# A change to a kernel

A Trainium2 kernel in raw Bass. Each change is traced through the code before it is run; then its result is given, and at the end why.

## The inputs

From the reference program:

~~~python
kernel_name = 'mk_conv_preact_d4_conv_nhwc768_r4_c496a2'
~~~

The reference program's inputs, by name, type and shape:

~~~text
x: float32 [16, 14, 14, 192]
L0_conv_Wx: float32 [576, 192]
L0_conv_bx: float32 [576]
L0_conv_Wh: float32 [576, 192]
L0_conv_bh: float32 [576]
L0_conv_Wp: float32 [192, 192]
L1_conv_qkv_w: float32 [192, 576]
L1_conv_qkv_b: float32 [576]
L1_conv_proj_w: float32 [192, 192]
L1_conv_proj_b: float32 [192]
L1_conv_rel_pos_h: float32 [31, 16]
L1_conv_rel_pos_w: float32 [31, 16]
L2_conv_gate_w: float32 [8, 192]
L2_conv_fc1_w: float32 [8, 512, 192]
L2_conv_fc1_b: float32 [8, 512]
L2_conv_fc2_w: float32 [8, 192, 512]
L2_conv_fc2_b: float32 [8, 192]
L2_conv_w1_w: float32 [512, 192]
L2_conv_w1_b: float32 [512]
L2_conv_w3_w: float32 [512, 192]
L2_conv_w3_b: float32 [512]
L2_conv_w2_w: float32 [192, 512]
L2_conv_w2_b: float32 [192]
L3_conv_qkv_w: float32 [576, 192]
L3_conv_qkv_b: float32 [576]
L3_conv_proj_w: float32 [192, 192]
L3_conv_proj_b: float32 [192]
L3_conv_rel_pos_h: float32 [27, 16]
L3_conv_rel_pos_w: float32 [27, 16]
~~~

## The kernel

This version passes the check below. Parts that the changes do not touch are left out, as marked.

~~~python
import numpy as np
import concourse.bass as bass
from concourse import mybir
from contextlib import ExitStack
f32, f32r = mybir.dt.float32, mybir.dt.float32r
bf16, fp16 = mybir.dt.bfloat16, mybir.dt.float16
ALU = mybir.AluOpType
ACT = mybir.ActivationFunctionType
AXIS = mybir.AxisListType
B, H, W, C = 16, 14, 14, 192
T = H * W
N = B * T
CP, CB = 96, 2
HEADS, HD = 12, 16
PAIRS = HEADS // 2
# ... lines 16 to 18 left out
TB = 2 * T
NT = N // TB
TH = T // 2
# ... lines 22 to 24 left out
class Scope:
# ... lines 26 to 37 left out
    def ps(self, name, banks=1):
        return self.stack.enter_context(self.nc.psum_tensor(f"{self.tag}_{name}", [128, banks, 512], f32))
# ... lines 40 to 42 left out
class GroupNorm:
    CHUNK = 4
    def __init__(self, s, x, xh, xl, place=None, in_psum=None, moments=None, taken=None, avg=None, loads=True):
# ... lines 46 to 60 left out
        else:
            bufs, at = {}, 0
            for n, shape in shapes.items():
                size = int(np.prod(shape[1:]))
                dims = {f"d{k}": d for k, d in enumerate(shape[1:])}
# ... lines 66 to 203 left out
class Moments:
# ... lines 205 to 207 left out
    def tile(self, dve, x, n, added):
        dve.wait_ge(added, 2 * n + 2)
        for b in (2 * n, 2 * n + 1):
            for k, width in enumerate(self.widths):
                dve.bn_stats(self.stats[:width, k, b, :], x(k, slice(b * T, (b + 1) * T))).then_inc(self.chan, 1)
        dve.wait_ge(self.chan, 4 * n + 4)
        for b in (2 * n, 2 * n + 1):
            for k, width in enumerate(self.widths):
# ... lines 216 to 220 left out
def product3(pe, out, wh, wl, xh, xl, start=True, stop=True, blocks=CB):
    terms = [(w, x, k) for k in range(blocks) for w, x in ((wh, xh), (wl, xh), (wh, xl))]
    for n, (w, x, k) in enumerate(terms):
        last = pe.matmul(out, w(k), x(k), start=start and n == 0, stop=stop and n == len(terms) - 1)
    return last
def gru_inputs(nc, x_in, group_avg, x_sb, xh, xl, wx_dram, gates_in, cand_in, ahead):
    ROWS_X = CP + 2
    with Scope(nc, "gi") as s:
# ... lines 229 to 232 left out
        ps = s.ps("ps", 4)
# ... lines 234 to 244 left out
        with nc.Block() as block:
# ... lines 246 to 262 left out
            def _(pe):
# ... lines 264 to 266 left out
                for n in range(NT):
                    norm.await_images(pe, 2 * n + 2)
                    cols = slice(n * TB, (n + 1) * TB)
                    for j in range(6):
                        i = n * 6 + j
                        if i >= 4:
                            old, gate = divmod(i - 4, 6)
# ... lines 274 to 284 left out
            def _(act):
                def middle(g):
                    n, j = divmod(g, 4)
                    act.wait_ge(r1, g + 1)
                    act.activation(part(n, j, 1), view(rest[:, g % 3, :]), ACT.Copy).then_inc(p1, 1)
                def tile(n):
                    for j in range(4):
                        g = n * 4 + j
                        act.wait_ge(summed, n * 6 + j + 1)
                        act.activation(part(n, j, 0), view(ps[:, (n * 6 + j) % 4, :TB]), ACT.Copy, scale=HSCALE).then_inc(p0, 1)
# ... lines 295 to 318 left out
def gru(nc, gates_in, cand_in, state, w, bhn, ident32, wo_dram, wo, ahead):
    with Scope(nc, "gru") as s:
# ... lines 321 to 349 left out
        with nc.Block() as block:
            @block.vector
            def _(dve):
# ... lines 353 to 365 left out
                link(dve.tensor_reduce(most[:, :], whole(w[:, :, :, :, :]), AXIS.X, ALU.max))
                link(dve.tensor_reduce(least[:, :], whole(w[:, :, :, :, :]), AXIS.X, ALU.min))
# ... lines 368 to 370 left out
                dve.tensor_reduce(most_all[:, :], ps_r[0:1, 0, :128], AXIS.X, ALU.max).then_inc(all_ready, 1)
# ... lines 372 to 480 left out
            def _(act):
                act.wait_ge(scale_ready, 2)
                act.activation(wp[:, 0], w[:, 0], ACT.Copy, scale=scale[:, 0:1]).then_inc(first_high, 1)
                act.activation(wp[:, 2], w[:, 1], ACT.Copy, scale=scale[:, 0:1]).then_inc(second_high, 1)
# ... lines 485 to 492 left out
def gru_out(nc, state, wo, x_sb, x_dram, stored, moments, w_raw, w_parts, xh):
    PARTS = 3
    with Scope(nc, "go") as s:
# ... lines 496 to 498 left out
        ps = s.ps("ps", 4)
# ... lines 500 to 506 left out
        with nc.Block() as block:
# ... lines 508 to 513 left out
            def _(act):
                for n in range(NT):
# ... lines 516 to 518 left out
                    act.activation(part(sh, n), whole(n), ACT.Copy).then_inc(high, 1)
                    if n == 3:
                        act.activation(wh[:, :, :, :], w_raw[0][:, :, :, :], ACT.Copy).then_inc(w_high, 1)
                    if n == 5:
                        act.activation(wvh[:, :, :], w_raw[1][:, :, :], ACT.Copy).then_inc(w_high, 1)
# ... lines 524 to 557 left out
def gru_layer(nc, ins, x_in, y_out, x_sb, x_stored, moments, ahead):
    with Scope(nc, "l0") as s:
# ... lines 560 to 568 left out
        with Scope(nc, "l0s") as s2:
            state = s2.sb("state", [128, T + 1, 2, B])
            wo = [s2.sb(n, [128, 2, CB, CP], f32r) for n in ("wo_high", "wo_low")]
            raw = [s2.sb("wqk_raw", [128, QUADS, CB, 128]), s2.sb("wv_raw", [128, CB, C])]
# ... lines 573 to 595 left out
QUADS = HEADS // 4
# ... lines 597 to 599 left out
AT_W = AT_REL + 2 * 28 * 56
AT_WO = AT_W + 2 * (QUADS * CB * 128 + CB * C)
AT_Q = AT_WO + 2 * QUADS * C
# ... lines 603 to 610 left out
class Ahead:
# ... lines 612 to 614 left out
    def place(self, at, *shape, dt=f32):
        self.count += 1
        return self.nc.alloc_sbuf_tensor_at(f"{self.tag}_ahead_{self.count}", [128, *shape], dt, offset=self.base + 4 * at)
    def weights(self):
        at, parts = AT_W, []
        for dims in ((QUADS, CB, 128), (CB, C), (QUADS, CB, CP)):
            for part in range(2):
                parts.append(self.place(at, *dims, dt=f32r))
                at += int(np.prod(dims))
# ... lines 624 to 632 stand in the diff
    LOADS, SLOTS = 3, 6
    PARTS = 4
    EACH = B // PARTS
    with Scope(nc, tag) as s:
        arena = Arena(nc, s, f"{tag}_arena", ATTENTION)
        padded = ahead.get("xh") if ahead else None
        xh, xl = arena.place(0, CB, N, dt=f32r) if padded is None else padded, arena.place(2 * N, CB, N, dt=f32r)
        probs = [arena.place(at, 2, TB) for at in (0, 2 * TB, 4 * TB, 6 * TB, AT_W, AT_W + 2 * TB)]
        rel_tiles = [arena.place(at, N, dt=f32r) for at in (2 * N, N)]
# ... lines 642 to 648 left out
        w_raw, at = [], AT_QKB
        for dims in ((QUADS, CB, 128), (CB, C), (28, 56), (QUADS, CB, CP)):
            w_raw.append(arena.place(at, *dims))
            at += int(np.prod(dims))
        pick_raw = arena.place(at, QUADS, 128)[:2 * HEADS]
        xy = arena.place(AT_QKA, CB, N)
        at, tail = AT_Q, []
        for part in range(3):
            tail.append(arena.place(at, 3 if part else 2, QUADS, TB, dt=f32r if part else f32))
            at += (3 if part else 2) * QUADS * TB
# ... lines 659 to 661 left out
        at = AT_W
        w_split = []
        for dims in ((QUADS, CB, 128), (CB, C), (QUADS, CB, CP)):
            if dims == (QUADS, CB, CP):
# ... lines 666 to 675 left out
        pick = s.sb("pick", [2 * HEADS, QUADS, 128], f32r)
        sums = s.sb("sums", [TH, 32])
        rec_parts = s.sb("rec_parts", [TH, 2, 32], f32r)
        mt, unit = s.sb("mt", [128, 2, 4], f32r), s.sb("unit", [128, TH], f32r)
        ps = s.ps("ps", 8)
# ... lines 681 to 694 left out
        qk_stored, rel_stored = [s.sem(f"qk{n}_stored") for n in range(QUADS)], s.sem("rel_stored")
        quarter_in = [s.sem(f"quarter{n}_in") for n in range(PARTS)]
        s_summed, max_ready = s.sem("s_summed"), s.sem("max_ready")
        t_summed, p_ready = s.sem("t_summed"), s.sem("p_ready")
        o_summed, even_kept, odd_kept, sums_stored = (s.sem(n) for n in "o_summed even_kept odd_kept sums_stored".split())
# ... lines 700 to 704 left out
        def qk_of(quad):
            return (qk_a, qk_b, qk_a)[quad]
        def rel_tile(r):
            quad, j = divmod(r, REL)
            return (rel_h0, rel_w0)[j // 7] if quad == 0 else rel_tiles[j // 7]
        def rel_out(r, low):
            tile, n = rel_tile(r)[low:low + 56, :], 2 * (r % 7)
            if r % REL < 7:
                return tile.rearrange("p (b h w) -> p h b w", b=B, h=H)[:, n:n + 2, :, :]
            return tile.rearrange("p (b h w) -> p w b h", b=B, h=H)[:, n:n + 2, :, :]
        def rel_bank(r):
            return REL0_BANK + r % 2 if r < REL else R_BANK
        def rel_sums(r):
            return ps[:56, rel_bank(r), :448].rearrange("p (u b w) -> p u b w", u=2, b=B)
        def kept_rows(g):
# ... lines 720 to 726 stand in the diff
                if j % 4 == 3:
                    item(NT + j // 4)
        def last_order(item, value):
            for n in range(2 * NT - 3):
                item(NT + 3 + n)
                if n < 8:
                    for i in range(EARLY_V + 2 * n, EARLY_V + 2 * n + 2):
                        value(i)
        with nc.Block() as block:
            @block.sync
            def _(sp):
# ... lines 738 to 764 left out
                def store_qk(quad, half, terms=range(5)):
                    sp.wait_ge(item_low, NT * quad + 4 * half + 4)
                    cols = slice(half * N // 2, (half + 1) * N // 2)
                    for n in terms:
                        rows, term, part = ((slice(0, 128), 0, 0), (slice(0, 64), 1, 1), (slice(64, 128), 1, 0),
                                            (slice(0, 64), 2, 0), (slice(64, 128), 2, 1))[n]
                        sp.dma_start(qk_dram[quad, rows, term, cols].bitcast(f32), qk_of(quad)[rows, part, cols].bitcast(f32)).then_inc(qk_stored[quad], 16)
                def store_rel(quad, which):
                    sp.wait_ge(rel_low, REL * quad + 7 * which + 7)
                    for part in range(2):
                        sp.dma_start(rel_dram[quad, :, 2 * part + which, :].bitcast(f32),
                                     rel_tile(REL * quad + 7 * which)[64 * part:64 * part + 56, :].bitcast(f32)).then_inc(rel_stored, 16)
                def load(p, part, piece):
                    quad, at = divmod(p, 2)
                    cols = slice(part * EACH * T, (part + 1) * EACH * T)
                    if piece == 0:
                        if p == 0:
                            sp.wait_ge(filled, 2)
                        else:
                            sp.wait_ge(t_summed, B * (p - 1) + EACH * (part + 1))
                        sp.wait_ge(qk_stored[quad], 160)
                    if piece == (0 if p == 0 else 2):
                        sp.wait_ge(rel_stored, 64 * (quad + 1))
                    if p == 0 and piece == 2:
                        sp.wait_ge(q_padded, 1)
                    qk = qk_dram[quad].rearrange("(a g h r) c n -> a g r c h n", a=2, g=2, h=2)[:, at].rearrange("a r c h n -> a (r c) h n")
                    rel = rel_dram[quad].rearrange("(g h r) c n -> g r c h n", g=2, h=2)[at].rearrange("r c h n -> (r c) h n")
                    dst, row, src = ((q, Q_ROWS, qk[0]), (k, Q_ROWS, qk[1]), (q, REL_ROWS, rel))[piece]
                    rows = src.shape[0]
                    sp.dma_start(dst[row:row + rows, :, cols].bitcast(f32), src[:, :, cols].bitcast(f32)).then_inc(quarter_in[part], 16)
                def store_sums(h):
                    p, half = divmod(h, 2)
                    sp.wait_ge(even_kept, 4 * (h + 1))
                    sp.wait_ge(odd_kept, 4 * (h + 1))
                    cols = slice(half * N // 2, (half + 1) * N // 2)
                    for head in range(2):
                        row = 64 * (p % 2) + 32 * head + HD
                        sp.dma_start(sums_dram[p, half, head:head + 1, :], o_quad[p // 2][row:row + 1, cols]).then_inc(sums_stored, 16)
# ... lines 803 to 807 left out
                def store_reciprocals(h):
                    p, half = divmod(h, 2)
                    sp.wait_ge(rec_low, h + 1)
                    sp.dma_start(rec_dram[half, :, 2 * p:2 * p + 2, :].rearrange("a h (c n) -> (h c) a n", n=32).bitcast(f32),
                                 rec_parts[:, :, :].bitcast(f32)).then_inc(rec_stored, 16)
                def load_spread(half):
                    sp.wait_ge(rec_stored, 16 * (2 * PAIRS - 1 + half))
                    cols = slice(half * N // 2, (half + 1) * N // 2)
                    sp.dma_start(spread[:, cols].bitcast(f32), rec_dram[half].rearrange("a h n -> (a h) n").bitcast(f32)).then_inc(spread_in[half], 16)
                def main_step(i):
                    p, b = divmod(i, B)
                    part, piece = divmod(b - EACH - 1, EACH)
                    if i < IMAGES and p + 1 < PAIRS and part >= 0 and piece < LOADS:
# ... lines 821 to 833 stand in the diff
                        cols = slice(n * TB, (n + 1) * TB)
                        sp.dma_start(xy[:CP, :, cols], x_in[:, :, cols]).then_inc(x_in_again, 16)
                    if i >= 12 and i % 8 == 4:
# ... lines 837 to 844 stand in the diff
                store_rel(0, 1)
                if x_stored is not None:
                    sp.wait_ge(x_stored, 16 * NT)
# ... lines 848 to 856 stand in the diff
                sp.wait_ge(t_summed, IMAGES)
                load_spread(0)
                store_reciprocals(2 * PAIRS - 1)
                load_spread(1)
                for place, source in extra:
                    sp.dma_start(place, source).then_inc(extra_in, 16)
                for m in range(NT):
                    sp.wait_ge(added, 2 * m + 2)
# ... lines 865 to 869 left out
            def _(pool):
# ... lines 871 to 876 left out
                for head in range(2):
                    pool.tensor_copy(k[:, head, :].rearrange("p (b t) -> p b t", b=B),
# ... lines 879 to 885 left out
                pool.wait_ge(rel_stored, 64)
                pool.memset(q[CP:, :, :].bitcast(f32), 0.0).then_inc(q_padded, 1)
                pool.wait_ge(q_padded, 1)
                def split_reciprocals(h):
                    pool.wait_ge(rec_ready, h + 1)
                    if h:
                        pool.wait_ge(rec_stored, 16 * h)
                    pool.tensor_copy(rec_parts[:, 0, :], sums[:, :]).then_inc(rec_high, 1)
                    pool.wait_ge(rec_high, h + 1)
                    pool.tensor_tensor(rec_parts[:, 1, :], sums[:, :], rec_parts[:, 0, :].bitcast(f32), ALU.subtract).then_inc(rec_low, 1)
                pool.wait_ge(item_summed, QUADS * NT)
# ... lines 897 to 906 stand in the diff
                    if n >= 3:
                        pool.wait_ge(y_summed, 2 * n - 4)
                    pool.tensor_tensor(ol[:, n % 3, :, :], hn[:, n % 2, :, :], oh[:, n % 3, :, :].bitcast(f32), ALU.subtract).then_inc(ol_ready, 1)
            @block.tensor
            def _(pe):
                def item(c):
                    quad, n = divmod(c, NT)
                    cols = slice(n * TB, (n + 1) * TB)
                    if quad == 0:
# ... lines 916 to 918 left out
                    for b in range(CB):
                        pe.matmul(ps[:, c % 4, :TB], wh[:, quad, b, :], xh[:, b, cols], start=b == 0, stop=False)
                        pe.matmul(ps[:, c % 4, :TB], wl[:, quad, b, :], xh[:, b, cols], start=False, stop=False)
                        last = pe.matmul(ps[:, c % 4, :TB], wh[:CP, quad, b, :], xl[:CP, b, cols], start=False, stop=b == CB - 1)
# ... lines 923 to 933 left out
                def rel(r):
                    quad, j = divmod(r, REL)
                    if r < REL:
                        if r >= 2:
                            pe.wait_ge(rel_low, r - 1)
                    else:
                        pe.wait_ge(rel_low, r)
                    high, low = (qk_of(quad)[:, part, :].rearrange("p (b h w) -> p h w b", b=B, h=H) for part in range(2))
                    for u in range(2):
                        n = 2 * j + u
                        def line(x):
                            return x[:, n, :, :].rearrange("p w b -> p b w") if n < H else x[:, :, n - H, :].rearrange("p h b -> p b h")
                        out = ps[:56, rel_bank(r), u * 224:u * 224 + 224]
                        pe.matmul(out, rh[:, n, :], line(high), start=True, stop=False)
                        pe.matmul(out, rl[:, n, :], line(high), start=False, stop=False)
                        last = pe.matmul(out, rh[:, n, :], line(low), start=False, stop=True)
                    last.then_inc(rel_summed, 1)
                def logits_by_query(g):
                    p, b = divmod(g, B)
                    if b % EACH == 0:
                        pe.wait_ge(quarter_in[b // EACH], 16 * LOADS * (p + 1))
                    if g >= 1:
                        pe.wait_ge(max_ready, g)
                    keys = slice(b * T, (b + 1) * T)
                    for head in range(2):
                        for half in range(2):
                            queries = slice(b * T + half * TH, b * T + (half + 1) * TH)
                            last = pe.matmul(ps[:TH, S_BANK + head, half * T:half * T + T], q[:, head, queries], k[:, head, keys],
                                             start=True, stop=True)
                    last.then_inc(s_summed, 1)
                def logits_by_key(g):
                    b = g % B
                    if g >= 2:
                        pe.wait_ge(p_ready, g - 1)
                    queries = slice(b * T, (b + 1) * T)
                    both = unit[:TH, :].rearrange("p (a t) -> p a t", a=1).to_broadcast([TH, 2, TH])
                    for head in range(2):
                        bank = ps[:TH, T_BANK + 2 * (g % 2) + head, :TB]
                        for half in range(2):
                            keys = slice(b * T + half * TH, b * T + (half + 1) * TH)
                            pe.matmul(bank[:, half * T:half * T + T], k[:, head, keys], q[:, head, queries],
                                      start=half == 0, stop=False, skip_group_check=True)
                    pe.wait_ge(max_ready, g + 1)
                    for head in range(2):
                        bank = ps[:TH, T_BANK + 2 * (g % 2) + head, :TB].rearrange("p (k t) -> p k t", k=2)
                        for half in range(2):
                            n = 2 * head + half
# ... lines 981 to 999 stand in the diff
                    norm.tensor(pe, mean_sums, var_sums)
                else:
                    norm.tensor_given(pe, mean_sums, var_sums, source_sums)
                if not w_ahead:
                    pe.wait_ge(w_low, 1)
                    pe.wait_ge(wv_low, 1)
                if padded is None:
                    pe.wait_ge(row_ready, 1)
# ... lines 1008 to 1010 left out
                        for i in range(4 * n, 4 * n + 4):
                            value(i)
                pe.wait_ge(item_low, NT)
                pe.wait_ge(rl_ready, 1)
                first_order(rel, item)
                last_order(item, value)
                pe.wait_ge(item_low, QUADS * NT)
                pe.wait_ge(v_ready, 2 * B)
# ... lines 1019 to 1033 stand in the diff
                def spread_tile(n):
                    if n % (NT // 2) == 0:
                        pe.wait_ge(spread_in[n // (NT // 2)], 16)
                    if n >= 1:
                        pe.wait_ge(hn_ready, QUADS * n)
                    for c in range(QUADS):
                        last = pe.matmul(ps[:, c, :TB], pick[:, c, :], spread[:, n * TB:(n + 1) * TB], start=True, stop=True)
                    last.then_inc(spread_summed, 1)
                spread_tile(0)
                spread_tile(1)
                for n in range(NT):
# ... lines 1045 to 1049 left out
                    for m in range(CB):
                        product3(pe, ps[:CP, 4 + 2 * (n % 2) + m, :TB], lambda c: woh[:, c, m, :], lambda c: wol[:, c, m, :],
                                 lambda c: oh[:, n % 3, c, :], lambda c: ol[:, n % 3, c, :], blocks=QUADS).then_inc(y_summed, 1)
            @block.scalar
            def _(act):
                def item(c):
                    quad, n = divmod(c, NT)
# ... lines 1057 to 1062 left out
                    if c == 2 * NT:
                        act.wait_ge(rel_summed, REL)
                        act.wait_ge(qk_stored[0], 160)
                    if c == 0:
                        act.wait_ge(weights_in, 16 if w_ahead else 48)
                    act.wait_ge(item_summed, c + 1)
                    act.activation(qk_of(quad)[:, 0, n * TB:(n + 1) * TB], ps[:, c % 4, :TB], ACT.Copy, scale=signs[:, 0:1]).then_inc(item_high, 1)
                def value(i):
                    act.wait_ge(v_summed, i + 1)
                    act.activation(v[:TH, i, :, :HD], ps[:TH, V_BANK + i % 2, :C].rearrange("p (h d) -> p h d", h=HEADS), ACT.Copy).then_inc(v_ready, 1)
                def rel(r):
                    if r == 0:
# ... lines 1075 to 1082 stand in the diff
                    item(n)
                    if n < 4:
                        for i in range(4 * n, 4 * n + 4):
                            value(i)
                def constants():
                    act.wait_ge(const_in, 16)
                    act.activation(unit[:TH, :], ident[:TH, :], ACT.Copy).then_inc(ident_ready, 1)
                    act.wait_ge(pick_in, 16)
                    act.activation(pick[:, :, :], pick_raw[:, :, :], ACT.Copy).then_inc(pick_ready, 1)
                if ahead is None:
                    constants()
                norm.scalar(act, var_sums, lambda n: first_items(n - 1) if n >= 1 else None)
                first_items(NT - 1)
                if ahead is not None:
# ... lines 1097 to 1119 stand in the diff
                        act.wait_ge(y_summed, 2 * n - 4)
                    act.activation(oh[:, n % 3, :, :], hn[:, n % 2, :, :], ACT.Copy).then_inc(oh_ready, 1)
            @block.vector
            def _(dve):
                def item(c):
                    quad, n = divmod(c, NT)
                    if c == NT and len(w_ahead) < 6:
                        dve.wait_ge(wo_low, 1)
                    if c == 0 and w_ahead:
                        dve.wait_ge(weights_in, 16)
                    dve.wait_ge(item_high, c + 1)
                    tile = qk_of(quad)
                    cols = slice(n * TB, (n + 1) * TB)
                    dve.scalar_tensor_tensor(tile[:, 1, cols], ps[:, c % 4, :TB], signs[:, 0:1], tile[:, 0, cols].bitcast(f32),
                                             ALU.mult, ALU.subtract).then_inc(item_low, 1)
# ... lines 1135 to 1145 stand in the diff
                if given is None:
                    norm.statistics(dve, mean_sums)
                else:
                    norm.spread_of_groups(dve, mean_sums, source_sums)
                if not w_ahead:
                    dve.wait_ge(weights_in, 48)
                    split(dve, w_raw[0][:, :, :, :], wh[:, :, :, :], wl[:, :, :, :], w_high, w_low, 0)
                    split(dve, w_raw[1][:, :, :], wvh[:, :, :], wvl[:, :, :], wv_high, wv_low, 0)
                norm.normalize(dve, alone=True, between=lambda b: item(b // 2 - 2) if b >= 4 and b % 2 == 0 and b < B else None)
                item(NT - 2)
                item(NT - 1)
# ... lines 1157 to 1181 stand in the diff
                        dve.tensor_tensor(hn[:, n % 2, c, :], ps[:, c, :TB], o_quad[c][:, n * TB:(n + 1) * TB], ALU.mult).then_inc(hn_ready, 1)
                divide(0)
                divide(1)
                dve.wait_ge(x_in_again, 16 * NT)
                for n in range(NT):
                    if n + 2 < NT:
                        divide(n + 2)
                    for m in range(CB):
# ... lines 1190 to 1199 left out
def route(nc, ins, x_dram, arena, rows_dram, logits, ident, packed, w13, w2s, wh, wl, w2h, w2l, moments, averages, choices):
    CHUNK, SLOTS = 4, 4
# ... lines 1202 to 1204 left out
    rows = arena.place(2 * N + 4 * T, SLOTS, 2, 128)
    with Scope(nc, "ro") as s:
# ... lines 1207 to 1212 left out
        ps = s.ps("ps", 4)
# ... lines 1214 to 1225 left out
        stored = [s.sem(f"stored{n}") for n in range(SLOTS)]
# ... lines 1227 to 1231 left out
        with nc.Block() as block:
            @block.sync
            def _(sp):
                sp.dma_start(g[:, :, :], ins["gate128"]).then_inc(const_in, 16)
                sp.dma_start(ident[:, :], ins["ident128"]).then_inc(const_in, 16)
                for n, loaded in enumerate(x_in):
# ... lines 1238 to 1243 left out
                for i in range(HALVES):
# ... lines 1245 to 1248 left out
                    sp.dma_start(rows_dram[i * TH:(i + 1) * TH].rearrange("t (k c) -> t k c", k=2),
                                 rows[:TH, i % SLOTS, :, :]).then_inc(stored[i % SLOTS], 16)
# ... lines 1251 to 1253 left out
                for slot in range(SLOTS):
                    sp.wait_ge(stored[slot], 16 * HALVES // SLOTS)
# ... lines 1256 to 1306 left out
            def _(act):
# ... lines 1308 to 1312 left out
                for b in range(B + 2):
                    if b == 9:
                        act.wait_ge(ahead_in, 32)
                        act.activation(wh[:, :, :, :], w13[:, :, :, :], ACT.Copy).then_inc(high_ready, 1)
                    if b == 11:
                        act.activation(w2h[:, :, :], w2s[:, :, :], ACT.Copy).then_inc(high_ready, 1)
# ... lines 1319 to 1324 left out
                    if b >= 2:
                        i = 2 * (b - 2)
                        act.wait_ge(turned, i + 1)
                        if i >= SLOTS:
                            act.wait_ge(stored[i % SLOTS], 16 * (i // SLOTS))
                        act.activation(logits[:TH, i, :], ps[:TH, i % 4, 128:152], ACT.Copy).then_inc(even_rows, 1)
                        act.activation(rows[:TH, i % SLOTS, :, :], ps[:TH, i % 4, :304].rearrange("p (k c) -> p k c", k=2)[:, :, :128],
                                       ACT.Copy).then_inc(even_rows, 1)
            @block.vector
            def _(dve):
# ... lines 1335 to 1363 left out
                for b in range(B + 3):
# ... lines 1365 to 1378 left out
                    if b >= 3:
# ... lines 1380 to 1382 left out
                        if i >= SLOTS:
                            dve.wait_ge(stored[i % SLOTS], 16 * (i // SLOTS))
                        dve.tensor_copy(rows[:TH, i % SLOTS, :, :],
# ... lines 1386 to 1393 left out
def mixture(nc, ins, x_dram, y_dram, arena, rows_dram, picked_dram, logits, ident, packed, wh, wl, w2h, w2l, moments, ahead, choices):
    GATHERS, OUTS, LAG = 6, 4, 5
# ... lines 1396 to 1403 left out
    at = AT_SHARED
# ... lines 1405 to 1411 left out
    for dims in ((QUADS, CB, 128), (CB, C), (QUADS, CB, CP)):
# ... lines 1413 to 1418 left out
    with Scope(nc, "mx") as s:
# ... lines 1420 to 1434 left out
        over_steps, before = s.sb("over_steps", [128, E, 25]), s.sb("before", [128, E, E])
# ... lines 1436 to 1439 left out
        at = 0
# ... lines 1441 to 1445 left out
        ps = s.ps("ps", 8)
# ... lines 1447 to 1467 left out
        def down_of(t):
            return ((m, slice(at, at + width), width) for m, (at, width) in enumerate(CHUNKS))
        with nc.Block() as block:
            @block.sync
            def _(sp):
# ... lines 1473 to 1477 left out
                for t in range(NT):
# ... lines 1479 to 1481 left out
                    for k, (at, width) in enumerate(CHUNKS):
# ... lines 1483 to 1498 left out
                    if t >= 1:
                        sp.wait_ge(y_ready, 2 * t)
                        for k, (at, width) in enumerate(CHUNKS):
                            sp.dma_start(y_dram[at:at + width, (t - 1) * TB:t * TB], yx[:width, (t - 1) % 3, k, :]).then_inc(stored[(t - 1) % 3], 16)
                sp.wait_ge(y_ready, 2 * NT)
                for k, (at, width) in enumerate(CHUNKS):
# ... lines 1505 to 1511 left out
                for n in range(NT):
                    sp.wait_ge(yg_ready, GATHERS * (n + 1))
                    for k, (at, width) in enumerate(CHUNKS):
# ... lines 1515 to 1518 left out
                for n in range(HALVES // GROUP):
# ... lines 1520 to 1525 left out
                    if n >= 2:
                        sp.wait_ge(added, 2 * (n - 1))
                        for k, (at, width) in enumerate(CHUNKS):
# ... lines 1529 to 1531 left out
                for k, (at, width) in enumerate(CHUNKS):
# ... lines 1533 to 1537 left out
            def _(pool):
# ... lines 1539 to 1562 left out
                for n in range(BLOCKS + LAG):
                    if n < BLOCKS:
                        gather(n)
                    if n >= LAG:
                        b = n - LAG
# ... lines 1568 to 1570 left out
                for n, (whole, high, low) in enumerate(zip(l3_raw, l3_parts[0::2], l3_parts[1::2])):
# ... lines 1572 to 1574 left out
            def _(pe):
# ... lines 1576 to 1685 left out
                for n in range(NT):
                    pe.wait_ge(gates_kept, n + 1)
                    for j in range(GROUP):
# ... lines 1689 to 1692 left out
                        for k, (at, width) in enumerate(CHUNKS):
# ... lines 1694 to 1697 left out
                        for k, (at, width) in enumerate(CHUNKS):
# ... lines 1699 to 1703 left out
            def _(act):
                def round_expert(e):
# ... lines 1706 to 1708 left out
                    act.activation(experts[:, e, HIGH0:], raw[e][:, LOW0:RAW], ACT.Copy).then_inc(w_high, 1)
                    act.activation(tmp[64:128, :2 * F], raw[e][64:128, :2 * F], ACT.Copy).then_inc(w_high, 1)
                    act.activation(experts[:64, e, :2 * F], raw[e][:64, :2 * F], ACT.Copy).then_inc(w_low, 1)
                act.wait_ge(m_diff, 1)
                act.activation(e2[:TH, :], den[:TH, :], ACT.Exp).then_inc(e2_ready, 1)
                act.wait_ge(small_in, 48)
                for i in range(4 * NT + 1):
# ... lines 1716 to 1720 left out
                    if i >= 1:
# ... lines 1722 to 1726 left out
                        act.activation(hh[:, t % 2, f, :], h32[:, j % 2, :], ACT.Copy).then_inc(hh_ready, 1)
# ... lines 1728 to 1730 left out
                def high(b):
# ... lines 1732 to 1734 left out
                    act.activation(bh[:, b % 2, :], ps_x[:, b % 2, :], ACT.Copy).then_inc(bh_ready, 1)
                high(0)
                for n in range(BLOCKS + 2):
# ... lines 1738 to 1744 left out
                    if 1 <= n <= BLOCKS:
# ... lines 1746 to 1749 left out
                        act.activation(hgh[:, b % 2, :], ps_h[:, b % 2, :], ACT.Copy).then_inc(hgh_ready, 1)
                    if n >= 2:
# ... lines 1752 to 1755 left out
                        act.activation(yl[:, b % 2, :], ps_y[:, b % 2, :C], ACT.Copy).then_inc(yl_ready, 1)
                def keep_gates(n):
                    act.wait_ge(gates_turned, n + 1)
                    act.activation(gate_cols[:3 * E, n, :], ps[:3 * E, 4 + n % 4, :TB], ACT.Copy).then_inc(gates_kept, 1)
# ... lines 1760 to 1762 left out
                for whole, high in zip(l3_raw, l3_parts[0::2]):
                    act.activation(high, whole, ACT.Copy).then_inc(l3_high, 1)
                for i in range(HALVES):
# ... lines 1766 to 1769 left out
                    act.activation(ym[:TH, n % 2, j, :], y1[:TH, n % 3, j, :], ACT.Copy, scale=w1[:TH, i:i + 1]).then_inc(scaled, 1)
            @block.vector
            def _(dve):
# ... lines 1773 to 1780 left out
                def largest(values, m, pick):
                    link(dve.tensor_reduce(m[:TH, :], values, AXIS.X, ALU.max))
                    link(dve.tensor_tensor(key[:TH, :, :], values, over(m), ALU.is_equal))
                    link(dve.tensor_tensor(key[:TH, :, :], key[:TH, :, :], rank, ALU.mult))
                    link(dve.tensor_reduce(km[:TH, :], key[:TH, :, :], AXIS.X, ALU.max))
# ... lines 1786 to 1812 left out
                def allot():
                    dve.wait_ge(ranked, 1)
                    link(dve.tensor_reduce(count[:, :], ps_total.rearrange("p (i e) -> p e i", e=E), AXIS.X, ALU.add))
                    link(dve.tensor_tensor(over_steps[:, :, :], count[:, :].rearrange("p (e a) -> p e a", a=1).to_broadcast([128, E, 25]),
                                           steps.rearrange("p (a n) -> p a n", a=1).to_broadcast([128, E, 25]), ALU.is_gt))
                    link(dve.tensor_reduce(blocks_of[:, :], over_steps[:, :, :], AXIS.X, ALU.add))
                    link(dve.tensor_tensor(before[:, :, :], blocks_of[:, :].rearrange("p (a e) -> p a e", a=1).to_broadcast([128, E, E]),
                                           earlier.rearrange("p (a e) -> p a e", e=E), ALU.mult))
                    link(dve.tensor_reduce(base[:, :], before[:, :, :], AXIS.X, ALU.add))
# ... lines 1822 to 1825 left out
                    for k, pick in ((0, pick1), (1, pick2)):
                        link(dve.tensor_tensor(key[:TH, :, :], pick[:TH, :, :], pos[:TH, :, :], ALU.mult))
                        link(dve.tensor_reduce(slot[:TH, k, :], key[:TH, :, :], AXIS.X, ALU.add))
# ... lines 1829 to 1835 left out
                    link(dve.tensor_reduce(expert_f[:, :], past[:, :, :], AXIS.X, ALU.add))
# ... lines 1837 to 1930 left out
                for n in range(NT):
# ... lines 1932 to 1936 left out
                    if n >= 1:
                        c = n - 1
                        dve.wait_ge(biased, c + 1)
                        for k, (at, width) in enumerate(CHUNKS):
# ... lines 1941 to 1946 left out
                for k, (at, width) in enumerate(CHUNKS):
# ... lines 1948 to 1962 left out
def build(nc, ins, out):
    scratch = {n: nc.dram_tensor(n, sh, f32r if n in ("qk", "rel", "rec") else f32, kind="Internal").ap() for n, sh in
               (("x1", [CP, CB, N]), ("x2", [C, N]), ("x3", [C, N]), ("qk", [QUADS, 128, 3, N]), ("rel", [QUADS, 56, 4, N]), ("sums", [PAIRS, 2, 2, N // 2]), ("rec", [2, 2, HEADS, N // 2]),
# ... lines 1966 to 1968 left out
    with Scope(nc, "to") as s:
# ... lines 1970 to 1975 left out
        attention_layer(nc, "l1", ins, scratch["x1"], halves(scratch["x2"]), scratch["qk"], scratch["rel"], scratch["sums"], scratch["rec"],
# ... lines 1977 to 1980 left out
        attention_layer(nc, "l3", ins, halves(scratch["x3"]), out, scratch["qk"], scratch["rel"], scratch["sums"], scratch["rec"], given=moments, ahead=later)
def selectors():
# ... lines 1983 to 1989 left out
    pick = np.zeros((2 * HEADS, QUADS, 4, 32), np.float32)
    for head in range(HEADS):
        pick[[head, HEADS + head], head // 4, head % 4] = 1.0
    return np.ascontiguousarray(np.concatenate([sel, ident], 1)), pick.reshape(2 * HEADS, QUADS, 128)
def lay_out_attention(tag, wqkv, bqkv, wo, bo, rel_h, rel_w):
    o = {}
    wqk = np.zeros((128, QUADS, CB, 128), np.float32)
    rows = wqkv[:, :2 * C].reshape(CB, CP, 2, QUADS, 4, HD)
    wqk[:CP] = rows.transpose(1, 3, 0, 2, 4, 5).reshape(CP, QUADS, CB, 128)
    wqk[CP, :, 0] = bqkv[:2 * C].reshape(2, QUADS, 4, HD).transpose(1, 0, 2, 3).reshape(QUADS, 128)
# ... lines 2000 to 2005 left out
    for n in range(H):
        for a, table in ((0, rel_h), (H, rel_w)):
            for head in range(4):
                r[0, head, :, a + n, head, :] = table[n:n + H][::-1].T
    o["_rel"] = r.reshape(128, H + W, 4 * H)
    w = np.zeros((QUADS, 4, 2, HD, C), np.float32)
    w[:, :, 0] = wo.reshape(QUADS, 4, HD, C)
    o["_wo"] = np.ascontiguousarray(w.reshape(QUADS, 128, CB, CP).transpose(1, 0, 2, 3))
# ... lines 2014 to 2089 left out
~~~

## The check

Each version is built for the chip and then run in the instruction-level simulator with its race detector on. The run must end, and the outputs must be finite and agree with the reference within bounds. A version can fail by a data race, a semaphore race, a deadlock, NaN or inf, wrong values, a read of memory that it has not written, or a refusal by the build. The simulator fills memory that was never written with NaN and refuses most reads of bytes that still belong to an earlier tile.

## Change 1, to the kernel above

~~~diff
--- before.py
+++ after.py
@@ -624,9 +624,10 @@
         return parts
 def attention_layer(nc, tag, ins, x_in, y_out, qk_dram, rel_dram, sums_dram, rec_dram, given=None, kept=None, extra=(), taken=None, ahead=None, x_here=None, x_stored=None):
     IMAGES = PAIRS * B
-    LAG = 4
+    STEPS, LAG = IMAGES // 2, 2
     REL = 14
-    REL_STEPS = (1, 2, 3, 4, 5, 6, 7, 8, 10, 12, 14, 16, 18, 20)
+    REL_FIRST = (0, 2, 4, 6, 7, 8, 9, 10, 11, 12, 13)
+    REL_SECOND = (1, 3, 5)
     S_BANK, R_BANK, T_BANK, O_BANK = 0, 2, 3, 7
     REL0_BANK, V_BANK = 4, 6
     EARLY_V = 16
@@ -720,7 +721,8 @@
             p, b = divmod(g, B)
             row = 64 * (p % 2)
             return o_quad[p // 2][row:row + 64, b * T:(b + 1) * T]
-        rel_of_step = {2 * B * quad + at: REL * (quad + 1) + j for quad in range(QUADS - 1) for j, at in enumerate(REL_STEPS)}
+        rel_first, rel_second = ({B * quad + at: REL * (quad + 1) + j for quad in range(QUADS - 1) for at, j in enumerate(order)}
+                                 for order in (REL_FIRST, REL_SECOND))
         def first_order(rel, item):
             for j in range(REL):
                 rel(j)
@@ -821,13 +823,15 @@
                         load(p + 1, part, piece)
                     if i < IMAGES and p > 0 and part < 0 and piece < LOADS:
                         load(p, part + PARTS, piece)
-                    if i % 5 == 3 and i < 50:
-                        store_qk(2, i // 25, [i // 5 % 5])
-                    if i - 1 in rel_of_step and rel_of_step[i - 1] % 7 == 6:
-                        quad, j = divmod(rel_of_step[i - 1], REL)
-                        store_rel(quad, j // 7)
-                    n = (i - 2 * B - REL_STEPS[-1] - 2) // 4
-                    if i == 2 * B + REL_STEPS[-1] + 2 + 4 * n and 0 <= n < NT:
+                    if 9 <= i < 19:
+                        store_qk(1, (i - 9) // 5, [(i - 9) % 5])
+                    if 23 <= i < 53 and i % 3 == 2:
+                        store_qk(2, (i - 23) // 15, [(i - 23) // 3 % 5])
+                    quad, at = divmod(i, 2 * B)
+                    if quad < QUADS - 1 and at in (8, 22):
+                        store_rel(quad + 1, at // 22)
+                    n = (i - 2 * B - 2 * len(REL_FIRST) - 1) // 4
+                    if i == 2 * B + 2 * len(REL_FIRST) + 1 + 4 * n and 0 <= n < NT:
                         if n == 0:
                             sp.wait_ge(rel_summed, QUADS * REL)
                             sp.wait_ge(qk_stored[2], 160)
@@ -837,8 +841,8 @@
                         store_sums((i - 12) // 8)
                     if i >= 14 and i % 8 == 6:
                         load_sums((i - 14) // 8)
-                    if i >= 21 and i % 8 == 5:
-                        store_reciprocals((i - 21) // 8)
+                    if i >= 24 and i % 8 == 0:
+                        store_reciprocals((i - 24) // 8)
                 for half in range(2):
                     store_qk(0, half)
                 store_rel(0, 0)
@@ -848,9 +852,7 @@
                 for part in range(PARTS):
                     for piece in range(LOADS):
                         load(0, part, piece)
-                for half in range(2):
-                    store_qk(1, half)
-                for i in range(IMAGES + LAG + 1):
+                for i in range(IMAGES + 2 * LAG + 1):
                     main_step(i)
                 store_reciprocals(2 * PAIRS - 2)
                 load_sums(2 * PAIRS - 1)
@@ -897,10 +899,7 @@
                 pool.wait_ge(v_ready, 2 * B)
                 pool.memset(v[:TH, :, :, HD:], 1.0).then_inc(ones_ready, 1)
                 pool.memset(v_flat[:TH, 2 * B * VW:], 0.0).then_inc(ones_ready, 1)
-                for g in range(IMAGES):
-                    if g >= 17 and g % 8 == 1:
-                        split_reciprocals((g - 17) // 8)
-                for h in range((IMAGES - 17 + 7) // 8, 2 * PAIRS):
+                for h in range(2 * PAIRS):
                     split_reciprocals(h)
                 for n in range(NT):
                     pool.wait_ge(oh_ready, n + 1)
@@ -981,19 +980,19 @@
                             last = pe.matmul(bank[:, :, half * TH:(half + 1) * TH], mt[:TH, g % 2, n:n + 1].to_broadcast([TH, TH]), both,
                                              start=False, stop=half == 1, skip_group_check=True)
                     last.then_inc(t_summed, 1)
-                def weigh_values(g):
-                    p, b = divmod(g, B)
-                    pe.wait_ge(p_ready, g + 2)
-                    if g >= 2:
-                        pe.wait_ge(even_kept, g // 2)
-                        pe.wait_ge(odd_kept, g // 2)
+                def weigh_values(pair):
+                    p, b = divmod(2 * pair, B)
+                    pe.wait_ge(p_ready, 2 * pair + 2)
+                    if pair >= 1:
+                        pe.wait_ge(even_kept, pair)
+                        pe.wait_ge(odd_kept, pair)
                     for keys in range(2):
                         for odd in range(2):
                             for head in range(2):
                                 row = 64 * odd + 32 * head
                                 place = (2 * (b + odd) + keys) * VW + (2 * p + head) * (HD + 1)
                                 last = pe.matmul(ps[row:row + 32, O_BANK, :T], v_flat[:TH, place:place + 32],
-                                                 probs[(g + odd) % SLOTS][:TH, head, keys * T:keys * T + T],
+                                                 probs[(2 * pair + odd) % SLOTS][:TH, head, keys * T:keys * T + T],
                                                  start=keys == 0, stop=keys == 1, skip_group_check=True)
                     last.then_inc(o_summed, 1)
                 if given is None:
@@ -1019,15 +1018,19 @@
                 pe.wait_ge(rel_low, REL)
                 pe.wait_ge(ones_ready, 2)
                 pe.wait_ge(ident_ready, 1)
-                for i in range(IMAGES + LAG):
-                    if i < IMAGES:
-                        logits_by_query(i)
-                    if i in rel_of_step:
-                        rel(rel_of_step[i])
-                    if i > LAG and (i - LAG) % 2 == 1:
-                        weigh_values(i - LAG - 1)
-                    if 1 <= i <= IMAGES:
-                        logits_by_key(i - 1)
+                for n in range(STEPS + LAG):
+                    if n < STEPS:
+                        logits_by_query(2 * n)
+                    if n >= LAG:
+                        weigh_values(n - LAG)
+                    if n in rel_first:
+                        rel(rel_first[n])
+                    if n < STEPS:
+                        logits_by_query(2 * n + 1)
+                        logits_by_key(2 * n)
+                        logits_by_key(2 * n + 1)
+                    if n in rel_second:
+                        rel(rel_second[n])
                 if len(w_ahead) < 6:
                     pe.wait_ge(wo_low, 1)
                 pe.wait_ge(pick_ready, 1)
@@ -1075,8 +1078,8 @@
                         norm.await_images(act, B)
                         if x_stored is not None:
                             act.wait_ge(x_stored, 16 * NT)
-                    if r >= REL and r % 7 == 0 and r > REL:
-                        act.wait_ge(rel_stored, 32 * (r // 7))
+                    if r == 2 * REL:
+                        act.wait_ge(rel_stored, 128)
                     act.wait_ge(rel_summed, r + 1)
                     act.activation(rel_out(r, 0), rel_sums(r), ACT.Copy).then_inc(rel_high, 1)
                 def first_items(n):
@@ -1097,23 +1100,27 @@
                     constants()
                 first_order(rel, item)
                 last_order(item, value)
-                def keep_even(g):
-                    act.wait_ge(o_summed, g // 2 + 1)
-                    if g == 2 * B:
+                def keep_even(pair):
+                    act.wait_ge(o_summed, pair + 1)
+                    if pair == B:
                         act.wait_ge(qk_stored[1], 160)
-                    act.activation(kept_rows(g), ps[:64, O_BANK, :T], ACT.Copy).then_inc(even_kept, 1)
-                for i in range(IMAGES + LAG):
-                    if 1 <= i <= IMAGES:
-                        g = i - 1
-                        act.wait_ge(t_summed, g + 1)
-                        if g >= SLOTS:
-                            act.wait_ge(o_summed, (g - SLOTS) // 2 + 1)
-                        banks = ps[:TH, T_BANK + 2 * (g % 2):T_BANK + 2 * (g % 2) + 2, :TB]
-                        act.activation(probs[g % SLOTS][:TH, :, :], banks, ACT.Exp).then_inc(p_ready, 1)
-                    if i > LAG and (i - LAG) % 2 == 1:
-                        keep_even(i - LAG - 1)
-                    if i in rel_of_step:
-                        rel(rel_of_step[i])
+                    act.activation(kept_rows(2 * pair), ps[:64, O_BANK, :T], ACT.Copy).then_inc(even_kept, 1)
+                def exponentials(g):
+                    act.wait_ge(t_summed, g + 1)
+                    if g >= SLOTS:
+                        act.wait_ge(o_summed, (g - SLOTS) // 2 + 1)
+                    banks = ps[:TH, T_BANK + 2 * (g % 2):T_BANK + 2 * (g % 2) + 2, :TB]
+                    act.activation(probs[g % SLOTS][:TH, :, :], banks, ACT.Exp).then_inc(p_ready, 1)
+                for n in range(STEPS + LAG):
+                    if n >= LAG:
+                        keep_even(n - LAG)
+                    if n in rel_first:
+                        rel(rel_first[n])
+                    if n < STEPS:
+                        exponentials(2 * n)
+                        exponentials(2 * n + 1)
+                    if n in rel_second:
+                        rel(rel_second[n])
                 for n in range(NT):
                     act.wait_ge(hn_ready, QUADS * n + QUADS)
                     if n >= 3:
@@ -1135,11 +1142,17 @@
                 def rel(r):
                     dve.wait_ge(rel_high, r + 1)
                     dve.tensor_tensor(rel_out(r, 64), rel_sums(r), rel_out(r, 0).bitcast(f32), ALU.subtract).then_inc(rel_low, 1)
-                def keep_odd(g):
-                    dve.wait_ge(o_summed, g // 2 + 1)
-                    if g == 2 * B + 1:
+                def keep_odd(pair):
+                    dve.wait_ge(o_summed, pair + 1)
+                    if pair == B:
                         dve.wait_ge(qk_stored[1], 160)
-                    dve.tensor_copy(kept_rows(g), ps[64:128, O_BANK, :T]).then_inc(odd_kept, 1)
+                    dve.tensor_copy(kept_rows(2 * pair + 1), ps[64:128, O_BANK, :T]).then_inc(odd_kept, 1)
+                def maxima(g):
+                    dve.wait_ge(s_summed, g + 1)
+                    if g >= 2:
+                        dve.wait_ge(t_summed, g - 1)
+                    dve.tensor_reduce(mt[:TH, g % 2, :], ps[:TH, S_BANK:S_BANK + 2, :TB].rearrange("p c (h k) -> p c h k", h=2),
+                                      AXIS.X, ALU.max, negate=True).then_inc(max_ready, 1)
                 def reciprocals(h):
                     dve.wait_ge(sums_in, 16 * (h + 1))
                     dve.reciprocal(sums[:, :], sums[:, :]).then_inc(rec_ready, 1)
@@ -1157,25 +1170,25 @@
                 norm.await_images(dve, B)
                 first_order(rel, item)
                 last_order(item, lambda i: None)
-                for i in range(IMAGES + LAG):
-                    if i < IMAGES:
-                        dve.wait_ge(s_summed, i + 1)
-                        if i >= 2:
-                            dve.wait_ge(t_summed, i - 1)
-                        dve.tensor_reduce(mt[:TH, i % 2, :], ps[:TH, S_BANK:S_BANK + 2, :TB].rearrange("p c (h k) -> p c h k", h=2),
-                                          AXIS.X, ALU.max, negate=True).then_inc(max_ready, 1)
-                    if i in rel_of_step:
-                        rel(rel_of_step[i])
-                    if i > LAG and (i - LAG) % 2 == 1:
-                        keep_odd(i - LAG)
-                    if i >= 17 and i % 8 == 1:
-                        reciprocals((i - 17) // 8)
+                for n in range(STEPS + LAG):
+                    if n < STEPS:
+                        maxima(2 * n)
+                    if n - 1 in rel_second:
+                        rel(rel_second[n - 1])
+                    if n >= LAG:
+                        keep_odd(n - LAG)
+                    if n < STEPS:
+                        maxima(2 * n + 1)
+                    if n in rel_first:
+                        rel(rel_first[n])
+                    if n >= 10 and n % 4 == 2:
+                        reciprocals((n - 10) // 4)
                 reciprocals(2 * PAIRS - 1)
                 def divide(n):
                     dve.wait_ge(spread_summed, n + 1)
                     if n == 0:
-                        dve.wait_ge(even_kept, IMAGES // 2)
-                        dve.wait_ge(odd_kept, IMAGES // 2)
+                        dve.wait_ge(even_kept, STEPS)
+                        dve.wait_ge(odd_kept, STEPS)
                     if n >= 2:
                         dve.wait_ge(ol_ready, n - 1)
                     for c in range(QUADS):
~~~

### Trace

1. The diff, hunk by hunk.
   - Constants: `STEPS = 48`, `LAG = 2` (in steps of two images), `REL_FIRST` and `REL_SECOND`.
   - Tables `rel_first` and `rel_second`, keyed by step.
   - SP: new trips for `store_qk(1)`, `store_qk(2)`, `store_rel`, the `xy` loads and `store_reciprocals`. `store_qk(1)` moves into the main loop, whose range becomes `IMAGES + 2 * LAG + 1`.
   - Pool: `split_reciprocals(h)` for h = 0..11 in one loop.
   - PE: `weigh_values(pair)` on `O_BANK` 7 and a paired main loop.
   - ACT: the `rel_stored` waits shrink to one, 128 at r = 28; `keep_even(pair)`, `exponentials` and the loop.
   - DVE: `keep_odd(pair)`, `maxima`, the loop with `rel` and `reciprocals`, and `divide`'s counts written as `STEPS`.

2. Constants: `PAIRS = 6`, `B = 16`, so `IMAGES = 96`, `STEPS = 48`; `NT = 8`, `QUADS = 3`. SP's loop is range(101), as before. The paired loops are range(50).

3. Rel order. On PE, n=0 gives rel 14 then 15, n=1 gives 16 and 17, n=2 gives 18 and 19, n=3 gives 20, and n=10 gives 27. Quad 2 takes n=16..26 for 28..41. ACT has the same order. DVE runs rel 14 at n=0, rel 15 then 16 at n=1, and 17 then 18 at n=2. Does PE's `pe.wait_ge(rel_low, r)` block? Rel 15 at the end of n=0 needs DVE's rel 14, which follows `maxima(1)`; that needs `s_summed` 2 from `logits_by_query(1)`, already issued. Rel 16 needs rel 15, which on DVE follows `maxima(2)`, fed by `logits_by_query(2)`. This closes.

4. Logits and maxima. `logits_by_query(2n+1)` waits `max_ready` 2n+1, met by `maxima(2n)`, whose `t_summed` wait 2n-1 was met in step n-1. `maxima(2n+1)` waits `t_summed` 2n, also from step n-1. `mt[:, g % 2]` is therefore rewritten only after `logits_by_key(g-2)`. T banks 3..6 are guarded by `p_ready` g-1. No cycle.

5. Values. `weigh_values(n-2)` waits `p_ready` 2n-2 and, for pair >= 1, both kept counts n-2, met by step n-1. `exponentials(6)` reuses `probs[0]` after `o_summed` 1, which is pair 0; g=7 also asks 1, and pair 0 read both slots. Bank 7 is rewritten only after both readers. At the end n=49 handles pair 47, so `divide`'s 48 is reached.

6. Does dropping ACT's wait at r=21 expose a tile? Rels 14..20 use `rel_tiles[0]` and 21..27 use `rel_tiles[1]`, so the first reuse is r=28. `act.wait_ge(rel_stored, 128)` covers all eight DMAs of quads 0 and 1, and quad 2's store waits `rel_low` 35, later. SP reaches `store_rel(1, 1)` at i=22 needing `rel_low` 28, DVE step 10, ahead of ACT's step 16. Closed.

7. SP stores. `store_qk(1)` runs at i=9..18, ten DMAs, 160. `load(2, 0, 0)` at i=21 waits 160. The `rel_stored` 128 needed at i=23 comes from i=8 and i=22. `store_qk(2)` runs at i=23, 26, ..., 50, ten DMAs, before `load(4, 0, 0)` at i=53. `store_rel(2, ·)` runs at i=40 and 54, before piece 2 at i=55. The `xy` loads start at i=55 and end at i=83, behind `rel_summed` 42 and `qk_stored[2]` 160. `keep_*` at pair 16 waits `qk_stored[1]` 160. All close.

8. Sums. `store_sums(h)` at i=12+8h needs kept count 4h+4, step 4h+5; the highest image begun there before the weighing is 8h+10, whose quarter 2h+2 was loaded by i=8h-1. The last is i=100, h=11. `load_sums(h)` in the loop is at i=14+8h up to 94, h=10. `store_reciprocals(h)` is at i=24+8h up to 96, h=9.

9. `store_reciprocals(h-1)` at 8h+16 now follows `load_sums(h)` at 8h+14; it used to precede it at 8h+13. Can the load overwrite `sums` while Pool still reads it? The body of `load_sums` is left out, so whether it waits on `rec_low` cannot be told; nothing is concluded.

10. DVE reciprocals, counted by hand. `if n >= 10 and n % 4 == 2: reciprocals((n - 10) // 4)` for n in range(50) gives n=10, 14, ..., 46, so h=0..9, ten calls. The next trip, h=10, would be n=50, outside range(50). After the loop stands only `reciprocals(2 * PAIRS - 1)`, h=11. The old loop, i in range(100) with i = 17 + 8h, ended at i=97, h=10, so it made eleven calls before the final one. The new code never calls `reciprocals(10)`.

11. Following that. After the loop `rec_ready` stands at 10. DVE's next instruction is `dve.wait_ge(sums_in, 16 * (h + 1))` with h=11, that is 192. `sums_in` is raised 16 by each `load_sums`; h=0..10 give 176. The twelfth is SP's `load_sums(2 * PAIRS - 1)`, which stands after `store_reciprocals(2 * PAIRS - 2)`. That one does `sp.wait_ge(rec_low, h + 1)` with h=10, value 11. Pool's `split_reciprocals(10)` does `pool.wait_ge(rec_ready, h + 1)`, 11, so `rec_low` stays at 10.

12. Could another path raise `rec_ready`? Its printed increment is the one in `reciprocals`, and DVE is past its loop. DVE waits for SP, SP for Pool, Pool for DVE. The Trainium skill's debugging page names an unsatisfiable set of semaphore waits as a usual cause of a hang. This holds on every schedule, in the first attention layer.

13. Weighing. The cycle of step 11 is certain from printed counts. The only competitor is step 9's ordering of `sums`, which rests on an omitted body. The forecast is a deadlock at the end of the first attention layer's image loop.

Verdict before the run: it deadlocks (chance of passing: 3 in 100).

### Result

The version deadlocked.

~~~text
DeadlockException: Deadlock detected!
simulate(): machine quiescent with 44 timeline(s) still parked — deadlock:
  core 0 I-21497: parked on SemWait { wait: SyncWait { sync_type: semaphore, id: 171, ant_name: Some("l1_rec_low"), wait_mode: sem_ge_imm, wait_value: Some(11), wait_reg: None }, receive_overhead_ns: 0 }
  core 0 I-21599: parked on SemWait { wait: SyncWait { sync_type: semaphore, id: 169, ant_name: Some("l1_rec_ready"), wait_mode: sem_ge_imm, wait_value: Some(11), wait_reg: None }, receive_overhead_ns: 8 }
  core 0 I-24325: parked on SemWait { wait: SyncWait { sync_type: semaphore, id: 167, ant_name: Some("l1_first_spread_in"), wait_mode: sem_ge_imm, wait_value: Some(16), wait_reg: None }, receive_overhead_ns: 29 }
~~~

## Trying a fix

Steps 10 to 12 found this: `l1_rec_low` 11 is SP's wait, `l1_rec_ready` 11 Pool's; spread_in 16 follows from them. The repair supplies `reciprocals(10)` after DVE's range(50). The order that step 9 left open, `rec_low` h before `load_sums(h)`, may need a wait too, so that wait is added.

~~~diff
--- before.py
+++ after.py
@@ -841,4 +841,6 @@
                         store_sums((i - 12) // 8)
                     if i >= 14 and i % 8 == 6:
+                        if i >= 22:
+                            sp.wait_ge(rec_low, (i - 14) // 8)
                         load_sums((i - 14) // 8)
                     if i >= 24 and i % 8 == 0:
@@ -1184,4 +1186,5 @@
                     if n >= 10 and n % 4 == 2:
                         reciprocals((n - 10) // 4)
+                reciprocals(2 * PAIRS - 2)
                 reciprocals(2 * PAIRS - 1)
                 def divide(n):
~~~

DVE now makes twelve calls. `reciprocals(10)` needs `sums_in` 176, raised by SP at i=94, so `rec_low` 11 and then the last load follow. The added wait at i=14+8h needs `split_reciprocals(h-1)`, which needs DVE step 6+4h and the store at i=8+8h, both reachable. What remains is a second fault in left-out lines or a race in the new rel and store order, which the deadlock could have hidden. Chance of passing: 86 in 100.

The patched version passed the check.

The run bears out that the missing call was the fault, since the added wait raises no count and so cannot have ended the deadlock; the patched version was not run on a chip. The patch cures it. The added `rec_low` wait rests on a guess about the left-out `load_sums`, no run tested it alone, and it may be more order than needed. Moving `store_reciprocals(h - 1)` back before `load_sums(h)` would also give that order.

## Why change 1 failed

A wait for a count above the sum of all reachable increments is met on no schedule; the rule comes from the code's counts, so a chip would hang as well. Before the change, DVE's loop over `range(IMAGES + LAG)` issued h = 0..10, the last at i = 97, and the call after it supplied h = 11, so every count up to 12 was reached.

The trace in hindsight. The forecast was right. Step 10 decided it, and step 11 named both waits for 11 that the message prints. Steps 10 and 11 hold, with one reservation: step 11's 176 rests on the left-out body of `load_sums`, while 192 follows from the printed wait. The cycle stands on SP's printed order.

Step 9 stayed open on that same body. The patched version adds a wait there, so its pass does not tell whether `load_sums` already had one.

To carry over. When a loop is re-indexed into larger steps and the last call of a series stands after it, list the trips that fire the series and check that the calls in the loop and those after it together leave no index out.
